# A change to a kernel

A Trainium2 kernel in raw Bass. Each change is traced through the code before it is run; then its result is given, and at the end why.

## The inputs

From the reference program:

~~~python
kernel_name = 'mk_decoder_postln_d1_seqx_r4_3a990d'
~~~

The reference program's inputs, by name, type and shape:

~~~text
x: float32 [4, 512, 512]
fside_BxS2xS2_0: float32 [4, 512, 512]
ctx_1024: float32 [4, 512, 256]
L0_attn_Wq: float32 [2048, 512]
L0_attn_Wk: float32 [512, 512]
L0_attn_Wv: float32 [512, 512]
L0_attn_Wo: float32 [512, 2048]
L0_ffn_up_weight: float32 [2048, 512]
L0_ffn_down_weight: float32 [512, 2048]
L0_ffn_up_scale: float32 [2048]
L0_ffn_down_scale: float32 [512]
L0_ffn_output_scale: float32 [1]
~~~

## The kernel

This version passes the check below. Parts that the changes do not touch are left out, as marked.

~~~python
from contextlib import ExitStack
import numpy as np
import concourse.bass as bass
from concourse import mybir
F32 = mybir.dt.float32
F32R = mybir.dt.float32r
BF16 = mybir.dt.bfloat16
ALU = mybir.AluOpType
ACT = mybir.ActivationFunctionType
AX = mybir.AxisListType
P = 128
B, L, D = 4, 512, 512
HQ, HKV, HD = 32, 8, 64
G = HQ // HKV
HF = HD // 2
KT = D // P
QT = L // P
TT = B * QT
SCALE = HD ** -0.5
MASKED = -1e38
# ... lines 21 to 27 stand in the diff
    with nc.sbuf_tensor("y", [P, TT, D], F32) as y, nc.sbuf_tensor("ident", [P, P], F32) as ident:
        build_attention(nc, x, x_t, wq_t, wkv_t, wo_t, cos_t, sin_t, y, ident)
        build_rest(nc, y, ident, fside, fside_t, ctx, ctx_t, up_t, down_t, up_s, down_s, out_s, out)
# ... lines 31 to 38 left out
def center(dve, link, yb, mv, std, inv):
    link(dve.reciprocal(inv, std))
    for t in range(QT):
        i = dve.tensor_scalar(yb[:, t, :], yb[:, t, :], mv[:, t, 0:1], inv[:, t:t + 1], ALU.subtract, ALU.mult)
    return i
def build_attention(nc, x, x_t, wq_t, wkv_t, wo_t, cos_t, sin_t, y, ident):
    with ExitStack() as es:
        def sb(name, shape, dt=F32):
            return es.enter_context(nc.sbuf_tensor(name, shape, dt))
        def pb(name, shape, dt=F32):
            return es.enter_context(nc.psum_tensor(name, shape, dt))
        def sem(name):
# ... lines 51 to 58 stand in the diff
        wkvT_hi = sb("wkvT_hi", [P, KT, P], F32R)
        wkvT_lo = sb("wkvT_lo", [P, KT, P], F32R)
        woT_hi = sb("woT_hi", [P, 2, D], F32R)
        woT_lo = sb("woT_lo", [P, 2, D], F32R)
        q_st = sb("q_st", [P, G, L], F32R)
        k_st = sb("k_st", [P, 2, 2, L], F32R)
        v_st = sb("v_st", [P, 2, KT, 3 * HD], F32R)
        cos_sb = sb("cos_sb", [P, L])
        sin_sb = sb("sin_sb", [P, L])
        mask = sb("mask", [P, L])
        q_tmp = sb("q_tmp", [P, 4, L])
        k_tmp = sb("k_tmp", [P, 2, L])
        probs = sb("probs", [P, 2, SCORES])
        pT_hi = sb("pT_hi", [P, PT_BLOCKS, P], F32R)
        pT_lo = sb("pT_lo", [P, PT_BLOCKS, P], F32R)
        o_part = sb("o_part", [P, L])
        o_sum = sb("o_sum", [P, L])
        o_hi = sb("o_hi", [P, 2, 2, L], F32R)
        o_lo = sb("o_lo", [P, 2, 2, L], F32R)
# ... lines 78 to 81 left out
        ln_stats = sb("ln_stats", [P, 2, QT, 6])
        ln_mv = sb("ln_mv", [P, 2, QT, 2])
# ... lines 84 to 90 stand in the diff
        x_in = [sem(f"x_in{b}") for b in range(B)]
        const_in = sem("const_in")
        raw_in = sem("raw_in")
        zeroed = sem("zeroed")
        consts = sem("consts")
        x_hi = sem("x_hi")
        x_lo = sem("x_lo")
        m0_full = sem("m0_full")
        m0_read = sem("m0_read")
        m1_full = sem("m1_full")
        m1_read = sem("m1_read")
        w_hi = sem("w_hi")
        w_lo = sem("w_lo")
# ... lines 104 to 119 left out
        exped = sem("exped")
        max_gate = sem("max_gate")
        v_gate = sem("v_gate")
        p_t = sem("p_t")
        p_hi = sem("p_hi")
        p_lo = sem("p_lo")
        pv = sem("pv")
# ... lines 127 to 129 left out
        r_repd = sem("r_repd")
# ... lines 131 to 134 left out
        o_his = sem("o_his")
        o_los = sem("o_los")
        def wait(eng, s, v):
# ... lines 138 to 148 stand in the diff
            return g * sum(len(w) for w in M0_ORDER) + (len(M0_BEFORE) + place(M0_ORDER, b, what))
        def m1_fill(g, b, what):
            if isinstance(g, int) and g == 0 and b == 0:
                assert what == "recip0"
                return 1
            return g * sum(len(w) for w in M1_ORDER) + (place(M1_ORDER, b, what) - (len(M1_ORDER[0]) - 1))
# ... lines 155 to 168 stand in the diff
            j = int(what[1]) if what != "kv" else 0
            if what[0] == "q":
                return [2, 0][j], *(t[:, 2 * j:2 * j + 2, :, :].rearrange("p k e c -> p (k e c)") for t in (wqT_hi, wqT_lo))
            if what == "kv":
                return 1, *(t[:, :, :].rearrange("p k c -> p (k c)") for t in (wkvT_hi, wkvT_lo))
# ... lines 174 to 182 stand in the diff
                for t in range([4, 1, 1, 1, 1][j]):
                    x_part(at)
# ... lines 185 to 212 stand in the diff
                sp.dma_start(y[:, b * QT:(b + 1) * QT, :], x_t[b].rearrange("p (k l) -> p k l", k=KT)).then_inc(x_in[b], 16)
            def load_x(b):
                sp.wait_ge(x_lo, KT * (b + 1))
                sp.dma_start(y[:, b * QT:(b + 1) * QT, :], x_v[b, :, :, :]).then_inc(x_in[b], 16)
            def move_k(u, buf):
                wait(sp, k_lo, u + 1)
                sp.dma_start(f32(k_st[HD:P, buf, 0, :]), f32(k_st[0:HD, buf, 0, :])).then_inc(k_dup, 16)
                sp.dma_start(f32(k_st[HD:P, buf, 1, :]), f32(k_st[0:HD, buf, 1, :])).then_inc(k_dup, 16)
            def move_q(u):
                for k, t in enumerate((1, 3, 0, 2)):
                    if k < 2:
                        sp.wait_ge(q_hi, u * 2 + (k + 1))
                    else:
                        sp.wait_ge(q_lo, u * 2 + (k - 1))
                    for h in range(G - 1):
                        wait(sp, scored, u * (4 * G) - (4 * G - 4 * h - 4))
                        sp.dma_start(f32(q_st[HF * k:HF * (k + 1), h, :]),
                                     q_tmp[HF * h:HF * (h + 1), t, :]).then_inc(q_moved, 16)
                for h in (G - 1,):
                    wait(sp, scored, u * (4 * G))
                    for k, t in enumerate((1, 3, 0, 2)):
                        sp.dma_start(f32(q_st[HF * k:HF * (k + 1), h, :]),
                                     q_tmp[HF * h:HF * (h + 1), t, :]).then_inc(q_moved_last, 16)
# ... lines 236 to 263 stand in the diff
            pool.wait_ge(zeroed, 1)
            pool.affine_select(out=ident[:, :], in_=ident[:, :], compare_op=ALU.not_equal, fill=1.0,
                               base=0, pattern=[[-1, P]], channel_multiplier=1).then_inc(consts, 1)
            pool.memset(mask[:, :], 0.0).then_inc(zeroed, 1)
            pool.memset(f32(pT_hi[:, 0, :]), 0.0).then_inc(consts, 1)
            pool.memset(f32(pT_lo[:, 0, :]), 0.0).then_inc(consts, 1)
            pool.wait_ge(zeroed, 2)
            pool.affine_select(out=mask[:, L - P:L], in_=mask[:, L - P:L], compare_op=ALU.is_ge, fill=MASKED,
# ... lines 272 to 275 left out
            def low_k(u, buf):
                pool.wait_ge(k_hi, u + 1)
                pool.tensor_tensor(k_st[0:HD, buf, 1, :], k_tmp[0:HD, 0, :], f32(k_st[0:HD, buf, 0, :]),
                                   ALU.subtract).then_inc(k_lo, 1)
            def rotate_q(u):
                pool.wait_ge(q_prod, (u + 1) * 4)
                pool.tensor_tensor(q_tmp[:, 0, :], q_tmp[:, 0, :], q_tmp[:, 1, :], ALU.subtract).then_inc(q_rot_even, 1)
                pool.tensor_tensor(q_tmp[:, 2, :], q_tmp[:, 2, :], q_tmp[:, 3, :], ALU.add).then_inc(q_rot_odd, 1)
            def low_q(u):
                for k in range(2):
                    pool.wait_ge(q_hi, u * 2 + (k + 1))
                    pool.tensor_tensor(q_tmp[:, 2 * k, :].bitcast(F32R), q_tmp[:, 2 * k, :], q_tmp[:, 2 * k + 1, :],
                                       ALU.subtract).then_inc(q_lo, 1)
            def low_weights(g, what):
                pool.wait_ge(w_hi, w_count(g, what))
                slot, hi, lo = weight_tiles(what)
                pool.tensor_tensor(lo, raw[:, slot, :], f32(hi), ALU.subtract).then_inc(w_lo, 1)
            def low_o(u, p, buf):
                pool.wait_ge(o_his, u * 2 + (p + 1))
                pool.tensor_tensor(o_lo[:, buf, p, :], o_sum[:, :], f32(o_hi[:, buf, p, :]),
                                   ALU.subtract).then_inc(o_los, 1)
            for what in ("q0", "q1", "kv"):
                low_weights(0, what)
            rotate_q(0)
            low_q(0)
# ... lines 301 to 339 stand in the diff
                act.wait_ge(m0_full, fill)
                act.activation(k_tmp[HD:P, 0, :], m0[HD:P, :], ACT.Copy).then_inc(v_copied, 1)
            def high_k(u, buf):
                act.wait_ge(k_rot, u + 1)
                wait(act, scored, (u - 1) * (4 * G))
                act.activation(k_st[0:HD, buf, 0, :], k_tmp[0:HD, 0, :], ACT.Copy).then_inc(k_hi, 1)
            def high_q(u, ks):
                for k in ks:
                    act.wait_ge((q_rot_even, q_rot_odd)[k], u + 1)
                    act.activation(q_tmp[:, 2 * k + 1, :].bitcast(F32R), q_tmp[:, 2 * k, :], ACT.Copy).then_inc(q_hi, 1)
            def high_v(fill, u, buf):
                act.wait_ge(m0_full, fill)
                wait(act, pv, (u - 1) * G)
                src = m0[:, 0:KT * HD].rearrange("p (k d) -> p k d", k=KT)
                act.activation(v_st[:, buf, :, 0:HD], src, ACT.Copy).then_inc(v_hi, 1)
                act.activation(v_st[:, buf, :, 2 * HD:3 * HD], src, ACT.Copy).then_inc(v_hi, 1)
            def exp(n, h, i):
                act.wait_ge(maxed, n * 4 + (i + 1))
                wait(act, r_done, n - 1)
# ... lines 359 to 364 stand in the diff
                a, c = (0, HD) if h % 2 == 0 else (HD, 0)
# ... lines 366 to 378 stand in the diff
                elif what == "kv":
                    copy_v(fill)
                elif what == "vT":
                    high_k(0, 0)
                    high_v(fill, 0, 0)
            for what in ("q0", "q1", "kv"):
                high_weights(0, what)
            prologue(x_part, step)
# ... lines 387 to 412 stand in the diff
                            x_part(t)
# ... lines 414 to 419 stand in the diff
                            exp(n + 1, (h + 1) % 2, 2)
                            exp(n + 1, (h + 1) % 2, 3)
                        if h == 0:
                            if nxt and prev:
                                high_k(u + 1, (b + 1) % 2)
                            if prev:
                                high_o(*before(g, b), 1)
                        if h == 1 and nxt:
                            high_v(m0_fill(g, b, "vT"), u + 1, (b + 1) % 2)
                        if h == 2:
# ... lines 430 to 438 stand in the diff
        def _(dve):
            def rope_k(u):
                dve.wait_ge(v_copied, u + 1)
                wait(dve, k_lo, u)
# ... lines 443 to 447 left out
                dve.sem_inc(m0_read, 1)
            def rope_q(fill, u, what):
                dve.wait_ge(m0_full, fill)
                if what == "even":
                    wait(dve, q_moved, u * (16 * 4 * (G - 1)))
                    wait(dve, q_moved_last, u * (16 * 4))
# ... lines 454 to 460 left out
                dve.sem_inc(m0_read, 1)
            def low_v(u, buf):
                dve.wait_ge(v_hi, (u + 1) * 2)
                dve.tensor_tensor(v_st[:, buf, :, HD:2 * HD], m0[:, 0:KT * HD].rearrange("p (k d) -> p k d", k=KT),
                                  f32(v_st[:, buf, :, 0:HD]), ALU.subtract).then_inc(m0_read, 1)
            def softmax_max(n, h, i):
                dve.wait_ge(scored, n * 4 + (i + 1))
                wait(dve, p_t, (n - 1) * 3)
                dve.sem_inc(max_gate, 1)
                dve.tensor_tensor_reduce(out=probs[:, h % 2, SO[i]:SO[i] + SW[i]], in0=ps_s[:, i % 2, 0:SW[i]],
                                         in1=mask[:, L - SW[i]:L], scale=-SCALE, scalar=3e38, op0=ALU.add,
                                         op1=ALU.min, accum_out=neg_max[:, h % 2, i:i + 1]).then_inc(maxed, 1)
            def add_o(n, h, q):
                dve.wait_ge(o_copied, n + 1)
                wait(dve, o_los, q)
                a = HD * (h % 2)
                dve.tensor_tensor(o_sum[a:a + HD, :], ps_o[a:a + HD, :], o_part[a:a + HD, :], ALU.add).then_inc(o_added, 1)
            def normalize(g, b, p):
                u = g * B + b
# ... lines 480 to 490 stand in the diff
                links[0] += 1
# ... lines 492 to 504 stand in the diff
                elif what == "vT":
# ... lines 506 to 510 left out
            dve.wait_ge(consts, 4)
# ... lines 512 to 533 stand in the diff
                                softmax_max(n + 1, (h + 1) % 2, 1)
                            if k == 0 and (prev or h > 0):
                                add_o(n - 1, (h - 1) % G, u * 2 + (h - 1) // 2)
                        for t in x_later(g, b, h):
                            x_part(t)
# ... lines 539 to 550 stand in the diff
                        dve.reciprocal(r_inv[:, :, h // 2, h % 2], row_sum[:, h % 2, :]).then_inc(r_done, 1)
                        if h == 0:
                            if prev:
                                normalize(*before(g, b), 1)
                            if nxt:
                                rope_q(m0_fill(g, b, "odd"), u + 1, "odd")
                        if h == 1 and nxt:
                            low_v(u + 1, (b + 1) % 2)
                        if h == 2:
                            normalize(g, b, 0)
                            if nxt2:
                                rope_k(u + 2)
                        if h == 3:
# ... lines 564 to 570 stand in the diff
                            if p == 1:
                                dve.wait_ge(m1_full, recip_fill(g, b, 0))
                            elif prev:
# ... lines 574 to 587 stand in the diff
            for i in range(QT):
# ... lines 589 to 592 left out
        def _(pe):
            def product(dst, terms):
                for j, (a, c) in enumerate(terms):
# ... lines 596 to 599 left out
            def project(fill, b_next, what):
                pe.wait_ge(m0_read, fill - 1)
                if what == "vT":
                    pe.sem_inc(v_gate, 1)
                    for t in range(KT):
                        i = pe.transpose(m0[:, HD * t:HD * (t + 1)], k_tmp[HD:P, 0, P * t:P * (t + 1)],
                                         ident[HD:P, HD:P])
                    i.then_inc(m0_full, 1)
                    return
                terms = []
                for k in range(KT):
                    if what == "kv":
                        a = (wkvT_hi[:, k, :], wkvT_lo[:, k, :])
                    else:
                        e = {"even": 0, "odd": 1}[what]
                        a = (wqT_hi[:, k, e, :], wqT_lo[:, k, e, :])
                    terms += split_terms(*a, xT_hi[:, b_next, k, :], xT_lo[:, b_next, k, :])
                product(m0[:, :], terms).then_inc(m0_full, 1)
            def scores(n, u, h, buf, i):
                if h == 0 and i == 0:
                    pe.wait_ge(k_dup, (u + 1) * 32)
                    pe.wait_ge(q_moved, (u + 1) * (16 * 4 * (G - 1)))
                if h == G - 1 and i == 0:
                    pe.wait_ge(q_moved_last, (u + 1) * (16 * 4))
                wait(pe, maxed, n * 4 + (i - 1))
# ... lines 625 to 638 stand in the diff
                steps = [(0, slice(1, 5), 0, 1), (1, slice(5, 8), P, 2), (3, slice(0, 9, 8), 2 * P, 2), (2, slice(9, 11), 2 * P, 3)]
                for j, (kt, blocks, q0, need) in enumerate(steps):
                    pe.wait_ge(p_lo, n * 3 + need)
                    for s, pT in enumerate((pT_hi, pT_lo)):
                        i = pe.matmul(ps_o[:, q0:L], v_st[:, buf, kt, v0:v0 + P], pT[:, blocks, :],
                                      start=(j == 0 and s == 0), stop=(j == 3 and s == 1))
                i.then_inc(pv, 1)
            def recips(g, b, p):
                idx = recip_fill(g, b, p)
                wait(pe, m1_read, idx - 1)
                pe.wait_ge(r_repd, (g * B + b) * 2 + (p + 1))
                for i in range(QT):
                    last = pe.transpose(m1[:, P * i:P * (i + 1)], r_rep[:, i, :, :].rearrange("p a d -> p (a d)"), ident[:, :])
                last.then_inc(m1_full, 1)
            def project_out(idx, u, buf, i, bank=m1[:, :]):
                if idx is not None:
                    pe.wait_ge(m1_read, idx - 1)
                pe.wait_ge(o_los, (u + 1) * 2)
                d = slice(P * i, P * (i + 1))
                terms = []
                for p in range(2):
                    terms += split_terms(o_hi[:, buf, p, d], o_lo[:, buf, p, d], woT_hi[:, p, :], woT_lo[:, p, :])
                product(bank, terms).then_inc(m1_full if idx is not None else tail_full, 1)
            pe.wait_ge(w_lo, w_count(0, "q1"))
            for j, what in enumerate(M0_BEFORE[:-1]):
                u = 1 if j == 4 else 0
                if what == "kv" and u == 0:
                    pe.wait_ge(w_lo, w_count(0, "kv"))
                if what == "vT":
                    pe.wait_ge(consts, 1)
                pe.wait_ge(x_lo, KT * (u + 1))
                project(j + 1, u, what)
            pe.wait_ge(consts, 4)
# ... lines 672 to 690 stand in the diff
                        if h == 0 and b != 1 and prev:
# ... lines 692 to 731 stand in the diff
I = D // 2
HT = 4 * D // P
# ... lines 734 to 776 left out
PIECES = 8
PIECE = HT * D * 2 // PIECES
def stages(chain, eng):
    return [s for _, e, c, s in PLAN if c == chain and e == eng and s[-1] != "+"]
def build_rest(nc, y, ident, fside, fside_t, ctx, ctx_t, up_t, down_t, up_s, down_s, out_s, out):
    with ExitStack() as es:
        def sb(name, shape, dt=F32):
            return es.enter_context(nc.sbuf_tensor(name, shape, dt))
        def pb(name, shape, dt=F32):
            return es.enter_context(nc.psum_tensor(name, shape, dt))
        def sem(name):
            return es.enter_context(nc.semaphore(name))
        def f32(ap):
            return ap.bitcast(F32)
        with nc.sbuf_tensor("stage", [P, PIECES // 2, PIECE], F32) as stage:
            pass
        x2T_hi = sb("x2T_hi", [P, 2, KT, L], F32R)
# ... lines 794 to 867 left out
        def wait(eng, s, v):
            if v > 0:
                eng.wait_ge(s, v)
        def x2_bank(t):
            return [p_b[:, :], pa[:, 0, :], pa[:, 1, :], p_b[:, :]][t]
        def after(eng, chain, e, b, stage_name):
            own = stages(chain, e)
            eng.wait_ge(done[chain + e], b * len(own) + own.index(stage_name) + 1)
        def ends(i, chain, e):
            i.then_inc(done[chain + e], 1)
        def run(eng, feed, a=None, b=None, f=None, n=None, s=None):
# ... lines 879 to 901 left out
        def _(sp):
            def piece(k):
                src = up_t if k < PIECES // 2 else down_t
                j = k % (PIECES // 2)
                sp.dma_start(stage[:, j, :], src[:, PIECE * j:PIECE * (j + 1)]).then_inc(piece_in[j], 16)
# ... lines 907 to 911 left out
            sp.dma_start(down_row[:, :], down_s.rearrange("(a d) -> a d", a=1).to_broadcast([P, D])).then_inc(small_in, 16)
# ... lines 913 to 951 left out
        def _(pool):
            pool.tensor_copy(ident8[:, :], ident[:, :]).then_inc(id_ready, 1)
            pool.memset(round_col[:, :], ROUND).then_inc(round_set, 1)
            def feed(p, j):
                n, _ = tile_of(p, j)
                if n is not None:
                    pool.wait_ge(hid_his, n + 1)
                    pool.tensor_tensor(hid_lo[:, n % 2, :], hid[:, n % 2, :], f32(hid_hi[:, n % 2, :]),
                                       ALU.subtract).then_inc(hid_los, 1)
# ... lines 961 to 973 left out
                    ends(pool.tensor_tensor(w_dn[:, t0 + 1, :], w_dn[:, t0 + 1, :], cm_b[:, :], ALU.mult), "B", "pool")
# ... lines 975 to 978 left out
                    ends(pool.tensor_tensor(y[:, n, :], y[:, n, :], pr[:, t % 2, :], ALU.add), "B", "pool")
# ... lines 980 to 986 left out
        def _(pe):
# ... lines 988 to 1068 left out
            def feed(p, j):
                n, m = tile_of(p, j)
                if n is not None:
# ... lines 1072 to 1076 left out
                    wait(pe, relued, n)
# ... lines 1078 to 1082 left out
                if m is not None:
                    b, h = divmod(m, HT)
                    pe.wait_ge(hid_los, m + 1)
                    for t in range(QT):
                        if h == 0:
                            wait(pe, dn_read, (b - 1) * QT + t + 1)
# ... lines 1089 to 1095 left out
        def _(act):
# ... lines 1097 to 1108 left out
            def a(b, name):
# ... lines 1110 to 1115 left out
                elif name[:6] == "xround":
                    after(act, "A", "dve", b, "xs")
                    wait(act, round_set, 1)
# ... lines 1119 to 1174 left out
            def feed(p, j):
                n, _ = tile_of(p, j)
                if n is not None:
# ... lines 1178 to 1180 left out
                    wait(act, hid_los, n - 1)
# ... lines 1182 to 1184 left out
                    act.activation(hid_hi[:, n % 2, :], hid[:, n % 2, :], ACT.Copy).then_inc(hid_his, 1)
            run("act", feed, a, b_, f, n_, signs)
        @block.vector
        def _(dve):
# ... lines 1189 to 1305 left out
            def f(b, name):
# ... lines 1307 to 1326 left out
                else:
                    dve.wait_ge(f_std, b + 1)
                    link(dve.reciprocal(norm_f[:, 1, :], norm_f[:, 0, :]))
                    for t in range(QT):
                        n = b * QT + t
                        dve.tensor_scalar(y[:, n, :], y[:, n, :], mv_f[:, t, 0:1], norm_f[:, 1, t:t + 1],
                                          ALU.subtract, ALU.mult).then_inc(f_done, 1)
# ... lines 1334 to 1378 left out
~~~

## The check

Each version is built for the chip and then run in the instruction-level simulator with its race detector on. The run must end, and the outputs must be finite and agree with the reference within bounds. A version can fail by a data race, a semaphore race, a deadlock, NaN or inf, wrong values, a read of memory that it has not written, or a refusal by the build. The simulator fills memory that was never written with NaN and refuses most reads of bytes that still belong to an earlier tile.

## Change 1, to the kernel above

~~~diff
--- before.py
+++ after.py
@@ -21,7 +21,9 @@
 SW = [P * (i + 1) for i in range(QT)]
 SO = [sum(SW[:i]) for i in range(QT)]
 SCORES = sum(SW)
-T_BANKS = [[(0, 0), (0, 1), (0, 2), (0, 3)], [(1, 1), (1, 2), (1, 3), (3, 3)], [(2, 2), (2, 3)]]
+T_BLOCKS = [[(0, 0), (0, 1), (0, 2), (0, 3)], [(1, 1), (1, 2), (1, 3), (3, 3)], [(2, 2), (2, 3)]]
+HALF = 2
+STEPS = B // HALF * HKV
 PT_FIRST = [1, 5, 9]
 PT_BLOCKS = 11
 def build(nc, x, x_t, wq_t, wkv_t, wo_t, fside, fside_t, ctx, ctx_t, up_t, down_t, up_s, down_s, out_s, cos_t, sin_t, out):
@@ -51,8 +53,8 @@
             return es.enter_context(nc.semaphore(name))
         def f32(ap):
             return ap.bitcast(F32)
-        xT_hi = sb("xT_hi", [P, B, KT, L], F32R)
-        xT_lo = sb("xT_lo", [P, B, KT, L], F32R)
+        xT_hi = sb("xT_hi", [P, HALF, KT, L], F32R)
+        xT_lo = sb("xT_lo", [P, HALF, KT, L], F32R)
         raw = sb("raw", [P, 3, D])
         wqT_hi = sb("wqT_hi", [P, KT, 2, P], F32R)
         wqT_lo = sb("wqT_lo", [P, KT, 2, P], F32R)
@@ -84,7 +86,7 @@
         ln_std = sb("ln_std", [P, 2, QT])
         ln_inv = sb("ln_inv", [P, 2, QT])
         ps_s = pb("ps_s", [P, 2, L])
-        ps_t = pb("ps_t", [P, 3, L])
+        ps_t = pb("ps_t", [P, 2, L])
         ps_o = pb("ps_o", [P, L])
         m0 = pb("m0", [P, L])
         m1 = pb("m1", [P, L])
@@ -138,11 +140,9 @@
             if not isinstance(v, int) or v > 0:
                 eng.wait_ge(s, v)
         M0_BEFORE = ["even", "odd", "kv", "vT", "kv", "even"]
-        M0_ORDER = [["odd", "vT", "kv", "even"]] * B
+        M0_ORDER = [["odd", "vT", "kv", "even"]] * HALF
         M1_ORDER = [["out3", "recip1", "out0", "out1", "recip0", "out2", "out3 early"],
-                    ["recip1", "out0", "out1", "recip0", "out2"],
-                    ["out3", "recip1", "out0", "out1", "recip0", "out2"],
-                    ["out3", "recip1", "out0", "out1", "recip0", "out2"]]
+                    ["recip1", "out0", "out1", "recip0", "out2"]]
         def place(order, b, what):
             return sum(len(w) for w in order[:b]) + order[b].index(what) + 1
         def m0_fill(g, b, what):
@@ -155,14 +155,18 @@
         def recip_fill(g, b, p):
             if p == 0:
                 return m1_fill(g, b, "recip0")
-            return m1_fill(g, b + 1, "recip1") if b < B - 1 else m1_fill(g + 1, 0, "recip1")
+            return m1_fill(g, b + 1, "recip1") if b < HALF - 1 else m1_fill(g + 1, 0, "recip1")
         def before(g, b):
-            return (g, b - 1) if b > 0 else (g - 1, B - 1)
-        U = HKV * B
+            return (g, b - 1) if b > 0 else (g - 1, HALF - 1)
+        U = STEPS * HALF
         tail_banks = [m1[:, :], m0[:, :], ps_s[:, 0, :], ps_s[:, 1, :]]
+        def is_step(g, k):
+            return isinstance(g, int) and g == k
+        def batch(g, b, half, back):
+            at = half * HALF + b - back
+            return at + HALF if not is_step(g, HKV) and back > b else at
         def weights_in(g, b, h):
-            last = isinstance(g, int) and g == HKV - 1
-            if b == 2 and not last:
+            if b == 0 and not is_step(g, STEPS - 1):
                 return [["kv"], ["q0", "q1"], [], []][h]
             return ["o0", "o1"] if (b, h) == (1, 0) else []
         def weight_tiles(what):
@@ -174,9 +178,10 @@
             return j, *(t[:, j, :] for t in (woT_hi, woT_lo))
         def w_count(g, what):
             if what[0] == "o":
-                return g * 5 + (4 + int(what[1]))
-            order = ["q0", "q1", "kv"] if isinstance(g, int) and g == 0 else ["kv", "q0", "q1"]
-            return g * 5 + (order.index(what) + 1)
+                return g * 5 + ((4 if is_step(g, STEPS - 1) else 7) + int(what[1]))
+            if is_step(g, 0):
+                return ["q0", "q1", "kv"].index(what) + 1
+            return g * 5 + (["kv", "q0", "q1"].index(what) - 1)
         def prologue(x_part, step):
             at = 0
             for j, what in enumerate(M0_BEFORE[:-1]):
@@ -185,28 +190,37 @@
                     at += 1
                 step(j + 1, what, 1 if j == 4 else 0)
         def x_later(g, b, h):
-            return range(8 + 4 * h, 12 + 4 * h) if isinstance(g, int) and g == 0 and b == 0 and h < 2 else []
-        def groups(eng, body):
-            body(0)
-            with eng.Fori(1, HKV - 1) as g:
-                body(g)
-            body(HKV - 1)
+            if is_step(g, HKV - 1) and h < 2:
+                return range(8 + 4 * b + 2 * h, 10 + 4 * b + 2 * h)
+            return []
+        def steps(eng, body):
+            body(0, 0)
+            with eng.Fori(1, HKV - 2) as g:
+                body(g, 0)
+            body(HKV - 2, 0)
+            body(HKV - 1, 0)
+            body(HKV, 1)
+            with eng.Fori(HKV + 1, STEPS - 2) as g:
+                body(g, 1)
+            body(STEPS - 2, 1)
+            body(STEPS - 1, 1)
         block = es.enter_context(nc.Block())
         @block.sync
         def _(sp):
             x_v = x.rearrange("b (t p) d -> b p t d", p=P)
-            def load_weights(g, items):
+            def load_weights(g, half, items):
+                w = g - HKV * half
                 for what in items:
                     slot = weight_tiles(what)[0]
                     if what == "kv":
-                        src = wkv_t[g, :, :]
+                        src = wkv_t[w, :, :]
                     else:
                         j = int(what[1])
-                        src = (wq_t if what[0] == "q" else wo_t)[g, :, D * j:D * (j + 1)]
+                        src = (wq_t if what[0] == "q" else wo_t)[w, :, D * j:D * (j + 1)]
                     sp.dma_start(raw[:, slot, :], src).then_inc(raw_in, 16)
-            load_weights(0, ["q0", "q1"])
+            load_weights(0, 0, ["q0", "q1"])
             sp.dma_start(y[:, 0:QT, :], x_t[0].rearrange("p (k l) -> p k l", k=KT)).then_inc(x_in[0], 16)
-            load_weights(0, ["kv"])
+            load_weights(0, 0, ["kv"])
             sp.dma_start(cos_sb[:, :], cos_t).then_inc(const_in, 16)
             sp.dma_start(sin_sb[:, :], sin_t).then_inc(const_in, 16)
             for b in range(1, B):
@@ -236,28 +250,28 @@
             move_q(0)
             move_k(0, 0)
             load_x(0)
+            sp.wait_ge(w_lo, w_count(0, "kv"))
+            load_weights(1, 0, ["q0", "q1", "kv"])
             sp.wait_ge(scored, 1)
             move_k(1, 1)
             load_x(1)
-            def body(g):
-                first = isinstance(g, int) and g == 0
-                last = isinstance(g, int) and g == HKV - 1
-                for b in range(B):
-                    u = g * B + b
+            def body(g, half):
+                last = is_step(g, STEPS - 1)
+                for b in range(HALF):
+                    u = g * HALF + b
+                    if not (last and b == HALF - 1):
+                        move_q(u + 1)
                     if b == 0:
-                        sp.wait_ge(w_lo, g * 5 + 3)
-                        load_weights(g, ["o0", "o1"])
-                    if b == 1 and not last:
-                        sp.wait_ge(w_lo, g * 5 + 5)
-                        load_weights(g + 1, ["q0", "q1", "kv"])
-                    if not (last and b == B - 1):
-                        move_q(u + 1)
-                    if not (last and b >= B - 2):
-                        move_k(u + 2, b % 2)
-                    if first and b == 0:
-                        load_x(2)
-                        load_x(3)
-            groups(sp, body)
+                        sp.wait_ge(w_lo, w_count(g - 1, "o1") if last else w_count(g + 1, "q1"))
+                        load_weights(g, half, ["o0", "o1"])
+                    if b == 1 and not (last or is_step(g, STEPS - 2)):
+                        sp.wait_ge(w_lo, w_count(g, "o1"))
+                        load_weights(g + 2, 1 if is_step(g, HKV - 1) or is_step(g, HKV - 2) else half, ["q0", "q1", "kv"])
+                    if not last:
+                        move_k(u + 2, b)
+                    if is_step(g, HKV - 1):
+                        load_x(HALF + b)
+            steps(sp, body)
         @block.gpsimd
         def _(pool):
             pool.memset(ident[:, :], 0.0).then_inc(zeroed, 1)
@@ -301,39 +315,41 @@
             for u in range(2):
                 rotate_k(u)
                 low_k(u, u)
-            def body(g):
-                first = isinstance(g, int) and g == 0
-                last = isinstance(g, int) and g == HKV - 1
-                for b in range(B):
-                    u = g * B + b
+            def body(g, half):
+                first = is_step(g, 0)
+                last = is_step(g, STEPS - 1)
+                for b in range(HALF):
+                    u = g * HALF + b
                     for what in weights_in(g, b, 0):
                         low_weights(g if what[0] == "o" else g + 1, what)
                     if not (first and b == 0):
-                        if not (last and b == B - 1):
+                        if not (last and b == HALF - 1):
                             low_k(u + 1, (b + 1) % 2)
                         low_o(u - 1, 1, (b + 1) % 2)
-                    if not (last and b == B - 1):
+                    if not (last and b == HALF - 1):
                         rotate_q(u + 1)
                         for what in weights_in(g, b, 1):
                             low_weights(g + 1, what)
                         low_q(u + 1)
                     low_o(u, 0, b % 2)
-                    if not (last and b >= B - 2):
+                    if not last:
                         rotate_k(u + 2)
-            groups(pool, body)
-            low_o(HKV * B - 1, 1, 1)
+            steps(pool, body)
+            low_o(U - 1, 1, 1)
         @block.scalar
         def _(act):
             def high_weights(g, what):
-                later = not (isinstance(g, int) and g == 0)
+                later = not is_step(g, 0)
                 if what[0] == "o":
-                    act.wait_ge(raw_in, g * 80 + 80)
+                    act.wait_ge(raw_in, g * 80 + (80 if is_step(g, STEPS - 1) else 128))
                     if later:
                         act.wait_ge(m1_full, m1_fill(g, 0, "out3 early"))
                 else:
-                    act.wait_ge(raw_in, g * 80 + 48)
-                    if later:
-                        act.wait_ge(m0_full, m0_fill(g - 1, 1, "kv") if what == "kv" else m0_fill(g - 1, 2, "odd"))
+                    act.wait_ge(raw_in, g * 80 + (16 if later else 48))
+                    if later and what != "kv":
+                        act.wait_ge(m0_full, m0_fill(g - 1, 0, "odd"))
+                    elif later:
+                        act.wait_ge(m0_full, 5 if is_step(g, 1) else m0_fill(g - 2, 1, "kv"))
                 slot, hi, _ = weight_tiles(what)
                 act.activation(hi, raw[:, slot, :], ACT.Copy).then_inc(w_hi, 1)
             def copy_v(fill):
@@ -359,6 +375,12 @@
                 act.activation(probs[:, h % 2, SO[i]:SO[i] + SW[i]], probs[:, h % 2, SO[i]:SO[i] + SW[i]], ACT.Exp,
                                bias=neg_max[:, h % 2, i:i + 1], scale=-1.0,
                                accum_out=row_sum[:, h % 2, i:i + 1]).then_inc(exped, 1)
+            def high_p(n, h, k):
+                act.wait_ge(p_t, n * 3 + (k + 1))
+                wait(act, pv, n)
+                w = len(T_BLOCKS[k])
+                act.activation(pT_hi[:, PT_FIRST[k]:PT_FIRST[k] + w, :],
+                               ps_t[:, (h + k) % 2, 0:P * w].rearrange("p (w c) -> p w c", c=P), ACT.Copy).then_inc(p_hi, 1)
             def copy_o(n, h):
                 act.wait_ge(pv, n + 1)
                 wait(act, o_added, n - 1)
@@ -366,13 +388,15 @@
                 act.activation(o_part[a:a + HD, :], ps_o[c:c + HD, :], ACT.Copy).then_inc(o_copied, 1)
             def high_o(g, b, p):
                 act.wait_ge(m1_read, recip_fill(g, b, p))
-                if not (isinstance(g, int) and g == 0 and b < 2):
+                if not is_step(g, 0):
                     act.wait_ge(m1_full, m1_fill(g, 0, "out3 early") if b == 1 else m1_fill(g, b, "out3"))
-                act.activation(o_hi[:, b % 2, p, :], o_sum[:, :], ACT.Copy).then_inc(o_his, 1)
+                act.activation(o_hi[:, b, p, :], o_sum[:, :], ACT.Copy).then_inc(o_his, 1)
             def x_part(t):
                 b, k = divmod(t, KT)
                 act.wait_ge(x_in[b], 16)
-                act.activation(xT_hi[:, b, k, :], y[:, t, :], ACT.Copy).then_inc(x_hi, 1)
+                if b >= HALF and k == 0:
+                    act.wait_ge(m0_full, m0_fill(HKV - 2, 1, "odd") if b == HALF else m0_fill(HKV - 1, 0, "odd"))
+                act.activation(xT_hi[:, b % HALF, k, :], y[:, t, :], ACT.Copy).then_inc(x_hi, 1)
             def step(fill, what, u):
                 if what == "odd":
                     high_q(0, (0, 1))
@@ -387,26 +411,21 @@
             high_k(1, 1)
             for i in range(QT):
                 exp(0, 0, i)
-            def body(g):
-                first = isinstance(g, int) and g == 0
-                last = isinstance(g, int) and g == HKV - 1
-                for b in range(B):
-                    u = g * B + b
-                    nxt = not (last and b == B - 1)
-                    nxt2 = not (last and b >= B - 2)
+            def body(g, half):
+                first = is_step(g, 0)
+                last = is_step(g, STEPS - 1)
+                for b in range(HALF):
+                    u = g * HALF + b
+                    nxt = not (last and b == HALF - 1)
+                    nxt2 = not last
                     prev = not (first and b == 0)
                     for h in range(G):
                         n = u * G + h
                         more = nxt or h < G - 1
                         if prev or h > 0:
                             copy_o(n - 1, (h - 1) % G)
-                        for k in range(3):
-                            act.wait_ge(p_t, n * 3 + (k + 1))
-                            wait(act, pv, n)
-                            w = len(T_BANKS[k])
-                            act.activation(pT_hi[:, PT_FIRST[k]:PT_FIRST[k] + w, :],
-                                           ps_t[:, k, 0:P * w].rearrange("p (w c) -> p w c", c=P),
-                                           ACT.Copy).then_inc(p_hi, 1)
+                        high_p(n, h, 0)
+                        high_p(n, h, 1)
                         for what in weights_in(g, b, h):
                             high_weights(g if what[0] == "o" else g + 1, what)
                         for t in x_later(g, b, h):
@@ -414,6 +433,7 @@
                         if more:
                             exp(n + 1, (h + 1) % 2, 0)
                             exp(n + 1, (h + 1) % 2, 1)
+                        high_p(n, h, 2)
                         if h == 1 and nxt:
                             high_q(u + 1, (0, 1))
                         if more:
@@ -430,9 +450,9 @@
                             if nxt2:
                                 copy_v(m0_fill(g, b, "kv"))
                             high_o(g, b, 0)
-            groups(act, body)
-            copy_o(HQ * B - 1, 3)
-            high_o(HKV - 1, B - 1, 1)
+            steps(act, body)
+            copy_o(U * G - 1, 3)
+            high_o(STEPS - 1, HALF - 1, 1)
             act.wait_ge(ln_var, 2)
             act.activation(ln_std[:, :, :], ln_std[:, :, :], ACT.Sqrt).then_inc(ln_root, 1)
         @block.vector
@@ -480,11 +500,12 @@
                 dve.wait_ge(m1_full, recip_fill(g, b, p))
                 dve.wait_ge(o_added, u * G + (2 * p + 2))
                 dve.tensor_tensor(o_sum[:, :], o_sum[:, :], m1[:, :], ALU.mult).then_inc(m1_read, 1)
-            def add_y(g, b, what):
-                if isinstance(g, int) and g == 0:
-                    dve.wait_ge(x_in[(b - (2 if what == "out3" else 1)) % B], 32)
+            def add_y(g, b, half, what):
+                to = batch(g, b, half, 2 if what == "out3" else 1)
+                if b == 1 and (is_step(g, 0) or is_step(g, HKV)):
+                    dve.wait_ge(x_in[to], 32)
                 dve.wait_ge(m1_full, m1_fill(g, b, what))
-                t = ((b - (2 if what == "out3" else 1)) % B) * QT + int(what[3])
+                t = to * QT + int(what[3])
                 dve.tensor_tensor(y[:, t, :], y[:, t, :], m1[:, :], ALU.add).then_inc(m1_read, 1)
             links = [0]
             def link(i):
@@ -492,13 +513,13 @@
                 i.then_inc(ln_step, 1)
                 dve.wait_ge(ln_step, links[0])
             def norm_variance(b):
-                dve.wait_ge(m1_read, m1_fill(HKV - 1, (b + 2) % B, "out3"))
+                dve.wait_ge(m1_read, m1_fill(HKV, 0, "out3 early"))
                 yb = y[:, b * QT:(b + 1) * QT, :]
                 variance(dve, link, yb, ln_stats[:, b], ln_mv[:, b], ln_std[:, b, :]).then_inc(ln_var, 1)
             def x_part(t):
                 b, k = divmod(t, KT)
                 dve.wait_ge(x_hi, t + 1)
-                dve.tensor_tensor(xT_lo[:, b, k, :], y[:, t, :], f32(xT_hi[:, b, k, :]), ALU.subtract).then_inc(x_lo, 1)
+                dve.tensor_tensor(xT_lo[:, b % HALF, k, :], y[:, t, :], f32(xT_hi[:, b % HALF, k, :]), ALU.subtract).then_inc(x_lo, 1)
             def step(fill, what, u):
                 if what == "kv":
                     rope_k(u)
@@ -512,22 +533,22 @@
             for i in range(QT):
                 softmax_max(0, 0, i)
             rope_q(len(M0_BEFORE), 1, "even")
-            def body(g):
-                first = isinstance(g, int) and g == 0
-                last = isinstance(g, int) and g == HKV - 1
-                for b in range(B):
-                    u = g * B + b
-                    nxt = not (last and b == B - 1)
-                    nxt2 = not (last and b >= B - 2)
+            def body(g, half):
+                first = is_step(g, 0)
+                last = is_step(g, STEPS - 1)
+                for b in range(HALF):
+                    u = g * HALF + b
+                    nxt = not (last and b == HALF - 1)
+                    nxt2 = not last
                     prev = not (first and b == 0)
                     for h in range(G):
                         n = u * G + h
                         more = nxt or h < G - 1
                         for k in range(3):
                             dve.wait_ge(p_hi, n * 3 + (k + 1))
-                            w = len(T_BANKS[k])
+                            w = len(T_BLOCKS[k])
                             d = slice(PT_FIRST[k], PT_FIRST[k] + w)
-                            dve.tensor_tensor(pT_lo[:, d, :], ps_t[:, k, 0:P * w].rearrange("p (w c) -> p w c", c=P),
+                            dve.tensor_tensor(pT_lo[:, d, :], ps_t[:, (h + k) % 2, 0:P * w].rearrange("p (w c) -> p w c", c=P),
                                               f32(pT_hi[:, d, :]), ALU.subtract).then_inc(p_lo, 1)
                             if k == 0 and more:
                                 softmax_max(n + 1, (h + 1) % 2, 0)
@@ -539,12 +560,12 @@
                         if more:
                             softmax_max(n + 1, (h + 1) % 2, 2)
                             softmax_max(n + 1, (h + 1) % 2, 3)
-                        if first and (b, h) == (B - 1, G - 1):
-                            dve.wait_ge(x_in[B - 1], 32)
+                        if (is_step(g, 0) or is_step(g, HKV)) and (b, h) == (HALF - 1, G - 1):
+                            dve.wait_ge(x_in[half * HALF + HALF - 1], 32)
                         if h == 0 and b != 1 and prev:
-                            add_y(g, b, "out3")
+                            add_y(g, b, half, "out3")
                         if h > 0 and prev:
-                            add_y(g, b, f"out{h - 1}")
+                            add_y(g, b, half, f"out{h - 1}")
                         dve.wait_ge(exped, n * 4 + 4)
                         if h % 2 == 0:
                             wait(dve, r_repd, u * 2 + h // 2)
@@ -564,7 +585,7 @@
                             if nxt2:
                                 rope_q(m0_fill(g, b, "even"), u + 2, "even")
                             if b == 0 and prev:
-                                add_y(g, b, "out3 early")
+                                add_y(g, b, half, "out3 early")
                         if h % 2 == 1:
                             p = h // 2
                             dve.wait_ge(r_done, n + 1)
@@ -574,14 +595,14 @@
                                 dve.wait_ge(m1_full, recip_fill(*before(g, b), 1))
                             dve.tensor_copy(r_rep[:, :, :, :],
                                             r_inv[:, :, p, :].unsqueeze(3).to_broadcast([P, QT, 2, HD])).then_inc(r_repd, 1)
-                        if last and b == B - 1 and h in (1, 2):
+                        if last and b == HALF - 1 and h in (1, 2):
                             norm_variance(h - 1)
-            groups(dve, body)
+            steps(dve, body)
             add_o(U * G - 1, 3, U * 2 - 1)
-            dve.wait_ge(m1_full, m1_fill(HKV, 0, "out3"))
+            dve.wait_ge(m1_full, m1_fill(STEPS, 0, "out3"))
             t = (B - 2) * QT + QT - 1
             dve.tensor_tensor(y[:, t, :], y[:, t, :], m1[:, :], ALU.add).then_inc(m1_read, 1)
-            normalize(HKV - 1, B - 1, 1)
+            normalize(STEPS - 1, HALF - 1, 1)
             dve.wait_ge(ln_root, 1)
             for b in range(2):
                 link(center(dve, link, y[:, b * QT:(b + 1) * QT, :], ln_mv[:, b], ln_std[:, b, :], ln_inv[:, b, :]))
@@ -625,14 +646,13 @@
                 w = max(2 * P, SW[i])
                 product(ps_s[:, i % 2, 0:w], [(q_st[:, h, P * i:P * (i + 1)], k_st[:, buf, s, 0:w]) for s in range(2)]
                         ).then_inc(scored, 1)
-            def transpose_probs(n, h):
-                for k, blocks in enumerate(T_BANKS):
-                    wait(pe, p_lo, (n - 1) * 3 + (k + 1))
-                    pe.wait_ge(exped, n * 4 + 4)
-                    for c, (kt, qt) in enumerate(blocks):
-                        at = SO[qt] + P * kt
-                        i = pe.transpose(ps_t[:, k, P * c:P * (c + 1)], probs[:, h % 2, at:at + P], ident[:, :])
-                    i.then_inc(p_t, 1)
+            def transpose_probs(n, h, k):
+                wait(pe, p_lo, n * 3 + (k - 1))
+                pe.wait_ge(exped, n * 4 + 4)
+                for c, (kt, qt) in enumerate(T_BLOCKS[k]):
+                    at = SO[qt] + P * kt
+                    i = pe.transpose(ps_t[:, (h + k) % 2, P * c:P * (c + 1)], probs[:, h % 2, at:at + P], ident[:, :])
+                i.then_inc(p_t, 1)
             def values(n, h, buf):
                 wait(pe, o_added, n)
                 v0 = 0 if h % 2 == 0 else HD
@@ -672,19 +692,20 @@
             for i in range(QT):
                 scores(0, 0, 0, 0, i)
             project(len(M0_BEFORE), 1, "even")
-            def body(g):
-                first = isinstance(g, int) and g == 0
-                last = isinstance(g, int) and g == HKV - 1
-                for b in range(B):
-                    u = g * B + b
-                    nxt = not (last and b == B - 1)
-                    nxt2 = not (last and b >= B - 2)
+            def body(g, half):
+                first = is_step(g, 0)
+                last = is_step(g, STEPS - 1)
+                for b in range(HALF):
+                    u = g * HALF + b
+                    nxt = not (last and b == HALF - 1)
+                    nxt2 = not last
                     prev = not (first and b == 0)
                     for h in range(G):
                         n = u * G + h
                         more = nxt or h < G - 1
                         ahead = (n + 1, u, h + 1, b % 2) if h < G - 1 else (n + 1, u + 1, 0, (b + 1) % 2)
-                        transpose_probs(n, h)
+                        transpose_probs(n, h, 0)
+                        transpose_probs(n, h, 1)
                         if more:
                             scores(*ahead, 0)
                             scores(*ahead, 1)
@@ -692,40 +713,41 @@
                             project_out(m1_fill(g, b, "out3"), u - 2, b % 2, 3)
                         if h > 0 and prev and (b, h) != (1, 1):
                             project_out(m1_fill(g, b, f"out{h - 1}"), u - 1, (b + 1) % 2, h - 1)
+                        transpose_probs(n, h, 2)
                         if more:
                             scores(*ahead, 2)
                             scores(*ahead, 3)
                         if h == 0:
                             if nxt:
-                                project(m0_fill(g, b, "odd"), (b + 1) % B, "odd")
+                                project(m0_fill(g, b, "odd"), (b + 1) % HALF, "odd")
                             if prev:
                                 recips(*before(g, b), 1)
                         if h == 1 and nxt:
-                            project(m0_fill(g, b, "vT"), (b + 1) % B, "vT")
+                            project(m0_fill(g, b, "vT"), (b + 1) % HALF, "vT")
                         if (b, h) == (1, 1):
                             pe.wait_ge(w_lo, w_count(g, "o1"))
                             project_out(m1_fill(g, b, "out0"), u - 1, 0, 0)
                         if h == 2:
                             if nxt2:
-                                if first and b < 2:
-                                    pe.wait_ge(x_lo, KT * (b + 3))
-                                if b == 2:
+                                if is_step(g, HKV - 1):
+                                    pe.wait_ge(x_lo, KT * (HALF + b + 1))
+                                if b == 0:
                                     pe.wait_ge(w_lo, w_count(g + 1, "kv"))
-                                project(m0_fill(g, b, "kv"), (b + 2) % B, "kv")
+                                project(m0_fill(g, b, "kv"), b, "kv")
                             recips(g, b, 0)
                         if h == 3:
                             if nxt2:
-                                if b == 2:
+                                if b == 0:
                                     pe.wait_ge(w_lo, w_count(g + 1, "q1"))
-                                project(m0_fill(g, b, "even"), (b + 2) % B, "even")
+                                project(m0_fill(g, b, "even"), b, "even")
                             if b == 0 and prev:
                                 project_out(m1_fill(g, b, "out3 early"), u - 1, (b + 1) % 2, 3)
                         values(n, h, b % 2)
-            groups(pe, body)
-            project_out(m1_fill(HKV, 0, "out3"), U - 2, 0, 3)
-            recips(HKV - 1, B - 1, 1)
-            pe.wait_ge(m1_read, m1_fill(HKV, 0, "recip1"))
-            pe.wait_ge(m0_read, m0_fill(HKV - 1, 2, "vT"))
+            steps(pe, body)
+            project_out(m1_fill(STEPS, 0, "out3"), U - 2, 0, 3)
+            recips(STEPS - 1, HALF - 1, 1)
+            pe.wait_ge(m1_read, m1_fill(STEPS, 0, "recip1"))
+            pe.wait_ge(m0_read, m0_fill(STEPS - 1, 0, "vT"))
             pe.wait_ge(maxed, U * G * 4)
             for i in range(QT):
                 project_out(None, U - 1, 1, i, tail_banks[i])
~~~

### Trace

1. Hunks in order.
- `T_BANKS` becomes `T_BLOCKS`; `HALF=2`, `STEPS=16`.
- `xT_hi/lo` shrink to two batches; `ps_t` goes from 3 banks to 2.
- M0/M1 orders cover 2 batches. `recip_fill`, `before`, `U`, `batch`, `weights_in`, `w_count`, `x_later` and `steps` are new or altered.
- SP: `load_weights` takes a half, step 1 weights load in the prologue, o/q/kv loads move, and `load_x(2)`, `load_x(3)` go to step 7.
- Pool, ACT, DVE, PE: bodies run over 2 batches. `high_p` is split out, its third part after two exps. `transpose_probs` takes k. Waits on `m0_full`, `m1_full`, `x_in`, `x_lo`, `w_lo` are re-derived, tails included.

2. `ps_t` with two banks. Number the fills s=3n+k. The bank `(h + k) % 2` over h=0..3 runs 0,1,0 / 1,0,1 / 0,1,0 / 1,0,1, which is s%2, and 12 fills per u keep the parity. Could PE overwrite fill s-2 while it is read? `wait(pe, p_lo, n*3 + (k - 1))` asks for s-1 increments, so the DVE subtract of s-2 has completed; that subtract waited on `p_hi`, so ACT has read too. For n=0 only k=2 waits (1). No two engines meet in a bank.

3. Deadlock from the interleave. PE: T0, T1, S0, S1, project_out, T2, S2, S3. ACT: P0, P1, exp0, exp1, P2, exp2, exp3. DVE: L0, max0, max1, L1, L2, max2, max3. T2 needs L0, which needs P0 and T0. exp0 and exp1 need max0 and max1, hence S0 and S1, issued before T2. P2 needs T2, L2 needs P2, and max2 needs S2. The project_out before T2 needs the previous m1 fill read: out0 needs recip1, read by `normalize` at h=0; out1 needs out0, added at h=1; out2 needs recip0, read at h=2. All lie in earlier heads. For (b,h)=(1,1), out0 comes after S3. No cycle.

4. `probs` reuse: `softmax_max(n+1)` waits `p_t` ≥ 3n, so head n-1, T2 included, is transposed. `pT_hi` keeps `wait(act, pv, n)`.

5. Fill counts. M1 has 12 per step. Step 0: recip0=1, recip1=8-6=2, out0=3, out1=4, recip0=5, out2=6; step 1 out3=12+1-6=7. Contiguous. Tail: out2(15,1)=186, `m1_fill(STEPS,0,"out3")`=187, recip1=188. M0: 6 before, 8 per step, (0,0) odd=7; the last fill is vT at (15,0), as the PE tail waits.

6. `w_count`. Prologue 1..3; step 0 then makes kv(1)=4, q0=5, q1=6, o0(0)=7, o1(0)=8; kv(2)=9. The formula gives 5-1=4, 5, 6, 7, 8 and 10-1=9. Last: o1(14)=78, o0(15)=75+4=79. Agreed.

7. `raw_in`. Prologue 48, step 1 loads bring 96, o(0) 128, q/kv(2) 176. ACT waits 96 for step 1 (80+16), 128 for o(0), 176 for step 2. Step 15: q/kv 1216, o(14) 1248, o(15) 1280=1200+80. Could two groups be in flight and mix counts? o loads wait `w_count(g + 1, "q1")`, q/kv loads wait `w_count(g, "o1")`, the prologue load waits 3, and the last o load waits 78. Each group is consumed before the next starts, which also frees the raw slots.

8. Is a load stuck behind an SP wait? At (g,0), `move_q(u+1)` needs q_hi/q_lo, behind weights q(g+1), loaded one step earlier, and scores through h=2. Then o(g) is loaded, before `move_k(u+2, 0)`, whose `low_k` sits after low_weights(o) on Pool at b=1. At b=1, q/kv(g+2) load before `move_k(u+2, 1)`, whose `low_k` sits behind kv(g+2). The order is right.

9. Weight overwrite. The last use of wq(g) is odd at (g,0), for u+1=(g,1); ACT waits `m0_fill(g - 1, 0, "odd")` with g+1 passed. The last kv(g) use is kv at (g-1,1), or prologue fill 5 for step 0: `5 if is_step(g, 1) else m0_fill(g - 2, 1, "kv")`. New uses at (g,0) h=2 and h=3 wait `w_lo`. The last wo(g-1) use is out3 early at (g,0); ACT waits on it, and out0 at (g,1) waits o1(g).

10. Slab switch. Loading for g=6 calls step 8, half 1: w=0; g=7 gives w=1; g=13 gives 7; g=14 loads none. `steps` visits 0, 1..5, 6, 7, 8, 9..13, 14, 15, the upper bound being exclusive as the old loop's use with body(HKV-1) shows.

11. xT reuse. Parts 8..11 fill slot 0 at (7,0) h=0,1. The last reader of batch 0 is odd for u=14, at (6,1); the wait is `m0_fill(HKV - 2, 1, "odd")`. Batch 1's last reader is odd at (7,0) h=0; the wait for batch 3 is that fill, and its parts run at (7,1). DVE follows through `x_hi`. PE at (7,0) h=2 waits `x_lo` 12, at (7,1) 16, both produced at h=0,1. Does `project(..., b, ...)` pick the right slot? u+2 has parity b, and odd takes (b+1)%2: yes.

12. y. `load_x(2)` waits x_lo 12 and `load_x(3)` waits 16, so x_t is consumed first. `batch`: g=1 b=0 gives out3→0, out0→1; g=8 b=0 gives 0 and 1 without the shift; g=8 b=1 gives 2; g=9 b=0 gives 2 and 3. "out3 early" takes back=1, giving 1 at g=8, as wanted. The `x_in` ≥ 32 waits occur at (0,1) and (8,1) for batches 0 and 2, and at h=3 for 1 and 3, before any add into them.

13. `o_hi` reuse: slot 0 waits out3(g,0), slot 1 waits out3 early(g,0), which read u-2. In the loop at g=1, `before` gives a symbolic step 0; the threshold is 7-6=1, positive and already met, with no reader to protect.

14. `norm_variance` waits 96+7-6=97: batch 1's last block; batch 0 finished earlier in step 8. It runs at step 15, later on DVE. The tail adds out3 into batch 2 and u=31 belongs to batch 3; the final adds are left out of view.

15. Space shrinks in SBUF and PSUM. Operand kinds are unchanged. The new register expressions are sums and products of the kinds already used.

16. No fault found. The riskiest access is PE's write into the two-bank `ps_t`, closed by `wait(pe, p_lo, n*3 + (k - 1))`; next is the xT slot overwrite, closed by the `m0_full` wait in `x_part`. The forecast is a pass, the residue being unseen lines.

Verdict before the run: it passes the check (chance of passing: 86 in 100).

### Result

The version deadlocked.

~~~text
DeadlockException: Deadlock detected!
simulate(): machine quiescent with 14 timeline(s) still parked — deadlock:
  Core 0: DVE waits for PE, PE waits for DVE.
  The program has branches, so an instruction said to be still to come may never run.
  Core 0: DVE is stuck at I-14986 (FusedRegOps, just before kernel.py:502): m1_full (Sem112) is 10 and must be >= 11. PE I-7418 (Matmult, kernel.py:617) adds 1 on each pass of its loop, and PE is stuck in that loop at I-7663; 85 more instructions would add to it.
  Core 0: PE is stuck at I-7663 (Matmult, kernel.py:671): r_repd (Sem142) is 5 and must be >= 9. DVE I-4255 (TensorCopy, kernel.py:596) adds 1 on each pass of its loop, and DVE is stuck in that loop at I-14986; 27 more instructions would add to it.
  Core 0: SP is stuck at I-251 (DMACopy, kernel.py:233): k_lo (Sem120) is 4 and must be >= 5. PL I-930 (TensorTensor, kernel.py:292) adds 1 on each pass of its loop, and PL is stuck in that loop at I-967; 12 more instructions would add to it.
~~~

## Trying a fix

DVE holds `m1_full` at 10 and needs 11, which is `m1_fill(1, 0, "recip0")` = 12 + 5 - 6. PE owes that fill in `recips(1, 0, 0)`, but waits there for `r_repd` 9 while it is 5. Two copies per u make 4 in step 0, and the copy at (1,0), h=1, makes the fifth. The unchanged `(g * B + b) * 2 + (p + 1)` gives 9, because B is still 4 while a step now holds HALF = 2 batches; step 0 hides this, since g is zero. SP's wait for `k_lo` 5 follows from the stall. The body loops over `range(HALF)` set it off. The repair has to count by HALF in `recips`, and in `normalize`, where `u = g * B + b` would next ask `o_added` for 18 instead of 10.

~~~diff
--- before.py
+++ after.py
@@ -497,5 +497,5 @@
                 dve.tensor_tensor(o_sum[a:a + HD, :], ps_o[a:a + HD, :], o_part[a:a + HD, :], ALU.add).then_inc(o_added, 1)
             def normalize(g, b, p):
-                u = g * B + b
+                u = g * HALF + b
                 dve.wait_ge(m1_full, recip_fill(g, b, p))
                 dve.wait_ge(o_added, u * G + (2 * p + 2))
@@ -667,5 +667,5 @@
                 idx = recip_fill(g, b, p)
                 wait(pe, m1_read, idx - 1)
-                pe.wait_ge(r_repd, (g * B + b) * 2 + (p + 1))
+                pe.wait_ge(r_repd, (g * HALF + b) * 2 + (p + 1))
                 for i in range(QT):
                     last = pe.transpose(m1[:, P * i:P * (i + 1)], r_rep[:, i, :, :].rearrange("p a d -> p (a d)"), ident[:, :])
~~~

At (1,0) `recips` now waits for `r_repd` 5, already reached, and fill 11 follows; `normalize` then waits for `o_added` 10, which DVE has reached by h=2. The last step ends at 64 copies and 128 additions, which match U = 32. No space or new wait is added. The remaining risk is a later fault past step 1, at the slab switch or in left-out lines, which the early stall hid; the printed counts there agree. Chance of passing: 88 in 100.

The patched version passed the check.

The run confirms the repair: the check passes with both lines counting by `HALF`, and no other fault shows. It was not run on a chip. The patch cures the fault, adds no order and gives up nothing of the change. Neither hunk was run alone, so the hang forecast at `o_added` rests on the printed arithmetic. The printed lines show no further place to mend.

## Why change 1 failed

A wait for a count must ask for a count at which the item it needs has been made, and the producer must be able to reach that count without anything that comes after the wait. So the threshold has to number the units as the producer does, here with the same stride. The rule comes from the code's counts and the run. Before the change the stride was right, because each body ran `for b in range(B)`. The waits cannot be met on a chip either, and the Trainium skill's page on debugging hangs lists unsatisfiable semaphore waits as a cause of hangs.

The trace in hindsight. Step 3 went wrong. It wrote "recip0, read at h=2" and closed with "No cycle" without evaluating the wait inside `recips` or those inside `normalize`. Step 5 checked the `m1_full` numbers of the recip fills, but no step counted `r_repd` or `o_added`.

Both helpers are printed. `recips` stands outside the edited lines, and the stale index of `normalize` sits just above the changed `add_y`. Meanwhile the bodies use `u = g * HALF + b` and feed `wait(dve, r_repd, u * 2 + h // 2)`. Putting g=1, b=0 into both forms would have shown the mismatch.

Step 16 therefore named the wrong place as riskiest: the `ps_t` and xT reuse that it feared is not what the run reports, and the patched version passes with both left as they were.

To carry over. When a loop's inner trip count changes, search the whole kernel, untouched helpers included, for every use of the old count in a unit index, and evaluate each such wait at the first step where g is not zero.
